# A change to a kernel

A Trainium2 kernel in raw Bass. Each change is traced through the code before it is run; then its result is given, and at the end why.

## The inputs

The reference program's inputs, by name, type and shape:

~~~text
x: float32 [8, 256, 256]
ctx_2048: float32 [8, 1601, 256]
mask_BxS2_bk0: bool [8, 1601]
L0_xattn_wq: float32 [256, 2048]
L0_xattn_wk: float32 [256, 512]
L0_xattn_wv: float32 [256, 512]
L0_xattn_wo: float32 [2048, 256]
L0_xattn_wk_ctx: float32 [256, 512]
L0_xattn_wv_ctx: float32 [256, 512]
L0_xattn_q_norm_w: float32 [128]
L0_xattn_k_norm_w: float32 [128]
L0_ffn_gate: float32 [8, 256]
L0_ffn_expert_bias: float32 [8]
L0_ffn_w1: float32 [8, 128, 256]
L0_ffn_w2: float32 [8, 256, 128]
L0_ffn_w3: float32 [8, 128, 256]
L0_ffn_shared_w1: float32 [128, 256]
L0_ffn_shared_w2: float32 [256, 128]
L0_ffn_shared_w3: float32 [128, 256]
L1_ffn_router_w: float32 [256, 8]
L1_ffn_gate_w: float32 [8, 256, 512]
L1_ffn_up_w: float32 [8, 256, 512]
L1_ffn_down_w: float32 [8, 512, 256]
~~~

## The kernel

This version passes the check below. Parts that the changes do not touch are left out, as marked.

~~~python
from contextlib import ExitStack
import concourse.bass as bass
from concourse import mybir
F32 = mybir.dt.float32
F32R = mybir.dt.float32r
BF16 = mybir.dt.bfloat16
U32 = mybir.dt.uint32
U8 = mybir.dt.uint8
ALU = mybir.AluOpType
ACT = mybir.ActivationFunctionType
AX = mybir.AxisListType
P = 128
B, L, D = 8, 256, 256
T = 1601
NH, NKV, HD = 16, 4, 128
GRP = NH // NKV
DC = D // P
TOK = B * L
NT = TOK // P
# ... lines 20 to 28 left out
E0, H0 = 8, 128
# ... lines 30 to 35 stand in the diff
        return ctx.enter_context(nc.sbuf_tensor(name, shape, dt))
    def psum(name, shape, dt=F32):
        return ctx.enter_context(nc.psum_tensor(name, shape, dt))
    def sem(name):
        sems.append(ctx.enter_context(nc.semaphore(name)))
        return sems[-1]
# ... lines 42 to 57 left out
NORM_TILES = 4
NORM_PARTS = NT // NORM_TILES
def norm_memory(sb, sem, name):
    return (sb(name + "_stats", [P, NT, 6]), sb(name + "_var_eps", [P, NT]),
            sem(name + "_stats_ready"), sem(name + "_var_ready"), sem(name + "_eps_added"), sem(name + "_rstd_ready"))
def norm_mean_var(nc, dve, x_sb, mean_var, memory, part):
    stats, _, stats_ready, var_ready, _, _ = memory
    tiles = range(part * NORM_TILES, (part + 1) * NORM_TILES)
    for t in tiles:
        nc.vector.bn_stats(stats[:, t, :], x_sb[:, t, :]).then_inc(stats_ready, 1)
    for t in tiles:
        dve.wait_ge(stats_ready, t + 1)
        nc.vector.bn_aggr(mean_var[:, t, :], stats[:, t, :]).then_inc(var_ready, 1)
def norm_rstd(nc, pool, mean_var, rstd, half, memory, part):
    _, var_eps, _, var_ready, eps_added, rstd_ready = memory
    tiles = slice(part * NORM_TILES, (part + 1) * NORM_TILES)
    pool.wait_ge(var_ready, (part + 1) * NORM_TILES)
    nc.gpsimd.tensor_scalar(var_eps[:, tiles], mean_var[:, tiles, 1], LN_EPS, 1.0, ALU.add, ALU.mult).then_inc(eps_added, 1)
    pool.wait_ge(eps_added, part + 1)
    nc.gpsimd.tensor_tensor(rstd[:, tiles], var_eps[:, tiles], half[:, 0:NORM_TILES], ALU.pow).then_inc(rstd_ready, 1)
GRAN = 1 + NKV
W1 = (2 * NKV + NH) * HD
LN_EPS, RMS_EPS = 1e-5, 1e-6
# ... lines 81 to 85 left out
    sb, _, sem = scope(ctx, nc)
# ... lines 87 to 90 left out
def self_projections(nc, x_sb, x_dram, const_loads, consts_loaded, w_dram, rope_dram, qw_dram, kw_dram, q_dram, k_dram, v_dram,
                     ctx_t_dram, ctx_w_dram, ctx_operands, mean_var, rstd, half, half_made, ident, ident_dram, sq_sum):
    wq_d, wk_d, wv_d = w_dram
    w2_hi, w2_lo, c_raw, c_hi, c_lo, c_loaded, c_hi_done, c_lo_done, w2_lo_done, _ = ctx_operands
    with ExitStack() as ctx:
        sb, psum, sem = scope(ctx, nc)
        stats = sb("stats1", [P, NT, 6])
        var_eps = sb("var_eps1", [P, NT])
# ... lines 99 to 105 left out
        xn = sb("xn1", [P, 2, D])
# ... lines 107 to 112 left out
        RB = 4
# ... lines 114 to 120 left out
        ps_t = psum("ps_t1", [P, 512])
# ... lines 122 to 125 left out
        WPIECES = W1 // 512
        x_loaded = [sem(f"x_loaded{n}") for n in range(X_PARTS)]
        w_loaded = [sem(f"w1_loaded{j}") for j in range(WPIECES)]
        ident_loaded, tab_loaded, w2_loaded = sem("ident_loaded"), sem("tab_loaded"), sem("w2_loaded")
        stats_ready, var_ready, eps_added, rstd_ready = sem("stats1s"), sem("var1s"), sem("eps1s"), sem("rstd1s")
        w_hi_done, w_lo_done, w2_hi_done = sem("w1_hi_done"), [sem(f"w1_lo_done{j}") for j in range(WPIECES)], sem("w2_hi_done")
        table_ready = sem("table_ready")
        xn_ready, xt_ready = sem("xn1_ready"), sem("xt1_ready")
# ... lines 134 to 261 left out
                def measure(t):
                    if t % X_TILES == 0:
                        dve.wait_ge(x_loaded[t // X_TILES], 16)
                    nc.vector.bn_stats(stats[:, t, :], x_sb[:, t, :]).then_inc(stats_ready, 1)
                    dve.wait_ge(stats_ready, t + 1)
                    nc.vector.bn_aggr(mean_var[:, t, :], stats[:, t, :]).then_inc(var_ready, 1)
# ... lines 268 to 290 left out
                def turn(g):
                    t, j, f = rotated(g)
                    tt = t % QT
                    which = 0 if j == 0 else 1
                    if j == 0:
                        dve.wait_ge(rms_done, t + 1)
                        if t >= 1:
                            dve.wait_ge(turned, 3 * (g - GRAN + 1))
                        nc.vector.tensor_tensor(normed[:, :].rearrange("p (h d) -> p h d", h=NKV),
                                                ps_p[:, 0, :].rearrange("p (h d) -> p h d", h=NKV),
                                                k_rms[:, t, :].unsqueeze(2).to_broadcast([P, NKV, HD]), ALU.mult).then_inc(normed_done, 1)
                        dve.wait_ge(normed_done, t + 1)
                        made = normed[:, :]
                    else:
                        dve.wait_ge(square_done, 3 * (f + 1))
                        made = ps_p[:, j, :]
                    if g >= RB:
                        dve.wait_ge(roped_done, g - RB + 1)
                    src = made.rearrange("p (h s d) -> p h s d", h=GRP, s=2)
                    dst = by_sin[:, g % RB, :].rearrange("p (h s d) -> p h s d", h=GRP, s=2)
                    for s in range(2):
                        sines = table[:, which, 1, tt, s * (HD // 2):(s + 1) * (HD // 2)]
                        nc.vector.tensor_tensor(dst[:, :, s, :], src[:, :, 1 - s, :],
                                                sines.unsqueeze(1).to_broadcast([P, GRP, HD // 2]), ALU.mult).then_inc(turned, 1)
                    nc.vector.tensor_tensor(by_cos[:, g % RB, :].rearrange("p (h d) -> p h d", h=GRP), made.rearrange("p (h d) -> p h d", h=GRP),
                                            table[:, which, 0, tt, :].unsqueeze(1).to_broadcast([P, GRP, HD]), ALU.mult).then_inc(turned, 1)
# ... lines 317 to 462 left out
    _, _, _, kq_loaded, v_loaded, wo_hi, wo_lo, first, (kq_hi, kq_lo, vv_hi, vv_lo) = operands[:9]
    w_hi, w_lo, c_raw, c_hi, c_lo, c_loaded, c_hi_done, c_lo_done, w_lo_done, _ = ctx_operands
# ... lines 465 to 468 left out
        sb, psum, sem = scope(ctx, nc)
# ... lines 470 to 482 left out
        ps_t = psum("ps_t2", [P, 2, 512])
# ... lines 484 to 755 left out
PC = 512
# ... lines 757 to 767 left out
    sb, _, sem = scope(ctx, nc)
# ... lines 769 to 788 left out
    raw_q, raw_k, _, kq_loaded = operands[:4]
# ... lines 790 to 794 left out
    _, _, raw_v, _, v_loaded = operands[:5]
    sp.dma_start(raw_v[:, :], v_dram[bass.ds(it, 1)].rearrange("a p k n -> p (a k n)")).then_inc(v_loaded, 16)
def attention(nc, q_dram, k_dram, v_dram, r_dram, x_sb, ident, ident_bf, mask_bf, ctx_operands, operands):
    _, _, _, kq_loaded, v_loaded, wo_hi, wo_lo, first, (kq_hi, kq_lo, vv_hi, vv_lo), _, q_scaled = operands
    with ExitStack() as ctx:
        sb, psum, sem = scope(ctx, nc)
        second = [sb(f"{name}_{part}1", shape, F32R) for name, shape in OPERANDS for part in ("hi", "lo")]
        q_hi, q_lo, k_hi, k_lo, v_hi, v_lo = zip(first, second)
        w2_hi, w2_lo, _, c_hi, c_lo = ctx_operands[:5]
# ... lines 804 to 811 left out
        ps_s = psum("ps_s", [P, 4, PC])
        ps_t = psum("ps_t", [P, 2, PC])
        ps_o = psum("ps_o", [P, 2, PC])
        scores_ready = sem("scores_ready")
        max_ready = sem("max_ready")
# ... lines 817 to 1162 left out
def moe_two_of_eight(nc, x_sb, norm_next, gate_dram, bias_dram, w1_dram, w3_dram, w2_dram, sw1_dram, sw3_dram, sw2_dram,
                     mean_var, rstd, half, ident, ident_bf, iota):
    with ExitStack() as ctx:
        sb, psum, sem = scope(ctx, nc)
        N = GT * P
        norm = norm_memory(sb, sem, "norm2")
# ... lines 1169 to 1173 left out
        xn = sb("xn4", [P, NT, D])
        xt = sb("xt4", [P, DC, TOK])
        score = sb("score4", [P, NT, E0])
        biased = sb("biased4", [P, NT, E0])
        best = sb("best4", [P, NT, 8])
        best_at = sb("best_at4", [P, NT, 8], U32)
# ... lines 1180 to 1198 left out
        score_exp = sb("score_exp4", [P, NT, E0])
        score_den = sb("score_den4", [P, NT, E0])
# ... lines 1201 to 1208 left out
        w_loaded = [sem(f"w4_loaded{e}") for e in range(E0)]
        sw_loaded, gate_loaded = sem("sw4_loaded"), sem("gate4_loaded")
        w_cast = sem("w4_cast")
        xn_ready, xt_ready, xt_copied = sem("xn4s"), sem("xt4s"), sem("xt4_copied")
        logits, score_exps, score_dens, scored, added = sem("logits4"), sem("score_exp4s"), sem("score_den4s"), sem("scored4"), sem("biased4s")
        maxed, indexed, idx_f = sem("best4s"), sem("best4_at"), sem("chosen4_at")
# ... lines 1215 to 1221 left out
        shared_done, summed, x_added = sem("shared4"), sem("summed4"), sem("x4_added")
        PAIRS = NT // 2
        with nc.Block() as block:
# ... lines 1225 to 1319 left out
                def choose():
                    dve.wait_ge(score_exps, 1)
                    nc.vector.tensor_scalar(score_den[:, :, :], score_exp[:, :, :], 1.0, None, ALU.add).then_inc(score_dens, 1)
                    dve.wait_ge(score_dens, 1)
                    nc.vector.reciprocal(score[:, :, :], score_den[:, :, :]).then_inc(scored, 1)
                    dve.wait_ge(scored, 1)
                    nc.vector.tensor_tensor(biased[:, :, :], score[:, :, :], bias[:, :].unsqueeze(1).to_broadcast([P, NT, E0]), ALU.add).then_inc(added, 1)
                    dve.wait_ge(added, 1)
                    for t in range(NT):
                        nc.vector.max(best[:, t, :], biased[:, t, :]).then_inc(maxed, 1)
                    dve.wait_ge(maxed, NT)
                    for t in range(NT):
                        nc.vector.max_index(best_at[:, t, :], best[:, t, :], biased[:, t, :]).then_inc(indexed, 1)
                    dve.wait_ge(indexed, NT)
                    nc.vector.tensor_copy(chosen_at[:, :, :], best_at[:, :, 0:2]).then_inc(idx_f, 1)
                    dve.wait_ge(idx_f, 1)
                    places = iota[:, 0:E0].unsqueeze(1).to_broadcast([P, NT, E0])
                    for n, (out, s) in enumerate(((first, is_first), (second, is_second))):
                        nc.vector.tensor_tensor(out[:, :, :], places, chosen_at[:, :, n:n + 1].to_broadcast([P, NT, E0]), ALU.is_equal).then_inc(s, 1)
                    dve.wait_ge(is_first, 1)
                    dve.wait_ge(is_second, 1)
                    nc.vector.tensor_tensor(chosen[:, :, :], first[:, :, :], second[:, :, :], ALU.add).then_inc(chosen_s, 1)
                    dve.wait_ge(chosen_s, 1)
                    nc.vector.tensor_tensor(weight[:, :, :], chosen[:, :, :], score[:, :, :], ALU.mult).then_inc(weighted, 1)
# ... lines 1344 to 1421 left out
            def _(pe):
                def turn(g):
                    pe.wait_ge(xn_ready, 2 * g + 2)
                    if g >= 4:
                        pe.wait_ge(xt_copied, g - 3)
                    for t in range(2):
                        for c in range(DC):
                            at = (t * DC + c) * P
                            last = nc.tensor.transpose(turned[g % 4][:, at:at + P], xn[:, 2 * g + t, c * P:c * P + P], ident[:, :])
                    last.then_inc(xt_ready, 1)
# ... lines 1432 to 1515 left out
                for k in range(STEPS0):
# ... lines 1517 to 1523 left out
# ... lines 1524 to 1530 stand in the diff
    KP = CT * P
    SL = 4
    RINGC = 4
    PIECES = [(0, 3), (3, 6), (6, 9), (9, CT)]
    with ExitStack() as ctx:
        sb, psum, sem = scope(ctx, nc)
# ... lines 1537 to 1545 left out
        xn = sb("xn5", [P, 2, D])
# ... lines 1547 to 1553 left out
        piece_sum = sb("piece_sum5", [P, 2, SL])
# ... lines 1555 to 1563 stand in the diff
        tl_first, xn_pool = sem("t5_lo_first"), sem("xn5_pool")
        mask_begun, store_begun = sem("mask5_begun"), sem("store5_begun")
        zeroed, pen_ready, scaled = sem("zeroed5"), sem("pen5s"), sem("rstd5s")
        xn_ready, xt_ready, xt_hi_done, xt_lo_done = sem("xn5s"), sem("xt5s"), sem("xt5_his"), sem("xt5_los")
# ... lines 1568 to 1573 stand in the diff
            if b < 2:
# ... lines 1575 to 1583 left out
        with nc.Block() as block:
            @block.sync
            def _(sp):
                def load_mask(b, j):
                    sp.dma_start(mask[:, j, :], mask_dram[bass.ds(b, 1), :].to_broadcast([P, T])).then_inc(m_loaded[j], 16)
                def load_t(b, x):
                    lo, hi = PIECES[x]
                    sp.dma_start(raw_t[:, lo:hi, :], ctx_t_dram[bass.ds(b * CT + lo, hi - lo)].rearrange("t p c n -> p t (c n)")).then_inc(t_loaded[x], 16)
                def load_r(b, x):
                    lo, hi = PIECES[x]
                    sp.dma_start(raw_r[:, lo:hi, :], ctx_dram[bass.ds(b, 1), lo * P:hi * P, :].rearrange("a (t p) d -> p (a t) d", p=P)).then_inc(r_loaded[x], 16)
                for x in range(4):
# ... lines 1596 to 1601 stand in the diff
                    sp.wait_ge(th_done, x + 1)
# ... lines 1603 to 1623 left out
            def _(pool):
# ... lines 1625 to 1633 left out
                def split_r(i, b, x):
# ... lines 1635 to 1638 left out
                    nc.gpsimd.tensor_tensor(r_lo[:, b % 2, lo:hi, :], raw_r[:, lo:hi, :], r_hi[:, b % 2, lo:hi, :].bitcast(F32),
                                            ALU.subtract).then_inc(rl_done, 1)
                def normalise(i, v):
                    tile = i * UB + v
# ... lines 1643 to 1648 stand in the diff
                def body(i, last):
                    for u in range(UB):
                        if exists(u + 4, last):
                            normalise(i, u + 4)
                        for x in (2 * (u % 2), 2 * (u % 2) + 1):
                            if not last:
# ... lines 1655 to 1660 stand in the diff
                body(LAST, True)
            @block.scalar
            def _(act):
# ... lines 1664 to 1669 left out
                def split_r(i, b, x):
# ... lines 1671 to 1674 left out
                    nc.scalar.activation(r_hi[:, b % 2, lo:hi, :], raw_r[:, lo:hi, :], ACT.Copy).then_inc(rh_done, 1)
                def exp(i, n, p):
                    lo, hi = cols(p)
                    if p == 0:
                        act.wait_ge(neg_max_ready, i * UB + n + 1)
                        if positive(i * UB + n - 1):
# ... lines 1681 to 1690 stand in the diff
                def high_x(i, v):
                    act.wait_ge(xt_ready, i * UB + v + 1)
                    if positive((i * UB + v - 1) * SL):
                        act.wait_ge(scores_ready, (i * UB + v - 1) * SL)
                    nc.scalar.activation(xt_hi[:, v % 2, :, :], ps_o[:, v % 2, D:2 * D].rearrange("p (c n) -> p c n", c=DC), ACT.Copy).then_inc(xt_hi_done, 1)
# ... lines 1696 to 1716 left out
                def body(i, last):
                    for u in range(UB):
                        for s in range(SL):
# ... lines 1720 to 1726 left out
                            if s % 2 == 1 and not (last and u >= 2):
# ... lines 1728 to 1733 stand in the diff
                                store_rows(i - 1, u + 2)
                body(0, False)
# ... lines 1736 to 1741 stand in the diff
            def _(dve):
                def normalise(i, v):
                    tile = bass.ds(i * UB + v, 1)
                    if positive(i * UB + v - 1):
                        dve.wait_ge(xt_ready, i * UB + v - 1)
                    nc.vector.tensor_scalar(xn[:, v % 2, :], x_sb[:, tile, :].rearrange("p a n -> p (a n)"),
# ... lines 1748 to 1781 left out
                def low(i, u, c):
# ... lines 1783 to 1787 left out
                    nc.vector.tensor_tensor(pt_lo[:, k % RINGC, 0:w], ps_t[:, k % 2, 0:w], pt_hi[:, k % RINGC, 0:w].bitcast(F32),
                                            ALU.subtract).then_inc(lo_done, 1)
                def add_x(i, u):
                    tile = bass.ds(i * UB + u, 1)
                    dve.wait_ge(inv_ready, i * UB + u + 1)
# ... lines 1793 to 1798 stand in the diff
                    nc.vector.tensor_scalar(rstd_scaled[:, tiles], rstd[:, tiles], float(D) ** -0.5, None, ALU.mult).then_inc(scaled, 1)
# ... lines 1800 to 1833 left out
                def body(i, last):
                    for u in range(UB):
                        for s in range(SL):
# ... lines 1837 to 1842 left out
                            if s == 1:
                                if positive(i * UB + u):
# ... lines 1845 to 1850 stand in the diff
                            negative_maximum(i, u + 2)
# ... lines 1852 to 1854 left out
                for i in range(1, LAST):
# ... lines 1856 to 1861 stand in the diff
                    if i * UB + v < 4:
                        pe.wait_ge(xn_ready, v + 1)
# ... lines 1864 to 1890 left out
                def transposes(i, u, c):
                    k = u * SL + c
# ... lines 1893 to 1898 stand in the diff
                def products(i, u, c):
# ... lines 1900 to 1909 left out
                    out = ps_o[:, u % 2, 0:D]
                    for n, blk in enumerate(blocks(c)):
                        p_hi, p_lo = pt_hi[:, k % RINGC, n * P:n * P + P], pt_lo[:, k % RINGC, n * P:n * P + P]
                        nc.tensor.matmul(out, p_hi, r_hi[:, b, blk, :], start=blk == 0, stop=False)
# ... lines 1914 to 1919 stand in the diff
# ... lines 1920 to 1925 left out
                def body(i, last):
                    for u in range(UB):
                        for s in range(SL):
# ... lines 1929 to 1934 stand in the diff
# ... lines 1935 to 1938 left out
# ... lines 1939 to 1955 stand in the diff
        upto = sb("upto6", [P, E1, E1])
        share = sb("share6", [P, E1])
        share_int = sb("share6_int", [P, E1])
        slots = sb("slots6", [P, E1])
        slots_upto = sb("slots_upto6", [P, E1, E1])
# ... lines 1961 to 1977 left out
# ... lines 1978 to 1989 stand in the diff
# ... lines 1990 to 1994 left out
# ... lines 1995 to 2029 stand in the diff
                                        best_f[:, :].unsqueeze(2).to_broadcast([P, NT, E1]), ALU.is_equal).then_inc(is_own, 1)
# ... lines 2031 to 2033 left out
                nc.vector.tensor_scalar(share[:, :], ps_n[:, NT * E1:], 1.0 / P, (P - 1) / (2 * P), ALU.mult, ALU.add).then_inc(shared, 1)
# ... lines 2035 to 2087 left out
                nc.vector.tensor_tensor(holds[:, :], beyond[:, :], fact[:, 0, :], ALU.add).then_inc(holds_ready, 1)
                dve.wait_ge(holds_ready, 1)
                nc.vector.tensor_scalar(write_at[:, :], holds[:, :], 1.0, None, ALU.subtract).then_inc(at_ready, 1)
                dve.wait_ge(table_ready, 1)
# ... lines 2092 to 2116 stand in the diff
                    last = nc.tensor.matmul(ps_n[:, (t + 1) * E1:].rearrange("p (n e) -> p n e", e=E1), ones_bf[:, :],
                                            onehot_bf[:, t:t + 1, :].to_broadcast([P, NT - t, E1]), start=False, stop=t == NT - 1, skip_group_check=True)
                last.then_inc(counted, 1)
                pe.wait_ge(facts_ready, 1)
                for t in range(NT):
                    if t % NORM_TILES == 0:
                        pe.wait_ge(in_lanes, t // NORM_TILES + 1)
                    last = nc.tensor.matmul(ps_f[:, :], in_lane[:, t, :], facts[:, t, :, :].rearrange("p n s -> p (n s)"), start=t == 0, stop=t == NT - 1)
# ... lines 2125 to 2142 stand in the diff
    LEAD = RING
    with ExitStack() as ctx:
        sb, psum, sem = scope(ctx, nc)
        xg = sb("xg7", [P, RING, D])
        xn = sb("xn7", [P, 2, D])
        xt = sb("xt7", [P, 2, DC, P])
# ... lines 2149 to 2160 left out
        xn_ready, xt_ready, xt_copied, gate_done, up_done = sem("xn7s"), sem("xt7s"), sem("xt7_copied"), sem("gate7"), sem("up7")
        sig_ready, silu_ready, hid_ready, ht_ready, ht_copied = sem("sig7s"), sem("silu7s"), sem("hid7s"), sem("ht7s"), sem("ht7_copied")
        y_done, made_ready = sem("y7s"), sem("made7s")
        with nc.Block() as block:
# ... lines 2165 to 2181 left out
            def _(pe):
                def turn_x(s):
# ... lines 2184 to 2188 left out
                    last.then_inc(xt_ready, 1)
                def expert(s):
                    return pe.value_load(expert_of[0:1, s:s + 1], min_val=0, max_val=E1 - 1)
                def hidden(s, e):
                    pe.wait_ge(xt_copied, s + 1)
# ... lines 2194 to 2199 stand in the diff
                        last.then_inc(done, 1)
                def turn_h(s):
# ... lines 2202 to 2204 left out
                    for c in range(HC1):
                        last = nc.tensor.transpose(ps_h[:, c * P:c * P + P], hid[:, c * P:c * P + P], ident[:, :])
                    last.then_inc(ht_ready, 1)
                def output(s, e):
# ... lines 2209 to 2221 stand in the diff
                for s in range(ESLOTS):
# ... lines 2223 to 2284 left out
def program(nc, x_dram, ctx_dram, ctx_t_dram, mask_dram, wq, wk, wv, wo, wk_ctx, wv_ctx, q_norm_w, k_norm_w,
            gate, expert_bias, w1, w3, w2, sw1, sw3, sw2, router_w, gate_w, up_w, down_w,
            ident_dram, iota_dram, upper_dram, causal_dram, rope_dram, out_dram):
    q_dram = nc.dram_tensor("q_scratch", (BG, P, GRP, L), F32).ap()
    k_dram = nc.dram_tensor("k_scratch", (BG, P, NK), F32).ap()
    v_dram = nc.dram_tensor("v_scratch", (BG, P, KB, HD), F32).ap()
    r_dram = nc.dram_tensor("r_scratch", (BG * GRP, L), F32).ap()
    x_rows = nc.dram_tensor("x_rows_scratch", (TOK, D), F32).ap()
    with ExitStack() as ctx:
        sb, _, sem = scope(ctx, nc)
        x_sb = sb("x_sb", [P, NT, D])
        ident = sb("ident", [P, P])
        ident_bf = sb("ident_bf", [P, P], BF16)
        iota = sb("iota", [P, P])
        upper_bf = sb("upper_bf", [P, P], BF16)
        ones_bf = sb("ones_bf", [P, P], BF16)
        causal_bf = sb("causal_bf", [P, PC], BF16)
        half = sb("half", [P, 64])
        mean_var = sb("mean_var", [P, NT, 2])
        rstd = sb("rstd", [P, NT])
# ... lines 2305 to 2308 left out
        with ExitStack() as context_ctx:
# ... lines 2310 to 2313 left out
            with ExitStack() as attention_ctx:
                operands = attention_operands(attention_ctx, nc)
                context_projections(nc, ctx_t_dram, k_norm_w, wo, q_dram, k_dram, v_dram, r_dram, half, ident,
                                    ((ident_bf, ident), (upper_bf, upper), (causal_bf, causal)), (consts_loaded, 48), ones_bf,
                                    sq_sum, ctx_operands, operands)
                attention(nc, q_dram, k_dram, v_dram, r_dram, x_sb, ident, ident_bf, causal_bf, ctx_operands, operands)
# ... lines 2320 to 2326 stand in the diff
        read_at = sb("read_at", [P, ESLOTS], U32)
# ... lines 2328 to 2338 stand in the diff
    import numpy as np
    import concourse.bacc as bacc
    from concourse.bass_utils import run_bass_kernel_spmd
    context = np.zeros((B, TP, D), np.float32)
# ... lines 2343 to 2356 left out
        ("ident", np.eye(P, dtype=np.float32)), ("iota", np.tile(np.arange(P, dtype=np.float32), (P, 1))),
# ... lines 2358 to 2368 left out
~~~

## The check

Each version is built for the chip and then run in the instruction-level simulator with its race detector on. The run must end, and the outputs must be finite and agree with the reference within bounds. A version can fail by a data race, a semaphore race, a deadlock, NaN or inf, wrong values, a read of memory that it has not written, or a refusal by the build. The simulator fills memory that was never written with NaN and refuses most reads of bytes that still belong to an earlier tile.

## Change 1, to the kernel above

~~~diff
--- before.py
+++ after.py
@@ -30,6 +30,7 @@
 E1, H1 = 8, 512
 HC1 = H1 // P
 ESLOTS = NT + E1 - 1
+EARLY_ROUTED = NT - 2
 def scope(ctx, nc):
     sems = []
     def sb(name, shape, dt=F32):
@@ -1524,7 +1525,11 @@
                     if k:
                         sums(k - 1)
                 sums(STEPS0 - 1)
-def memory_attention(nc, x_sb, norm, ctx_t_dram, ctx_dram, mask_dram, x_rows, rows_written, mean_var, rstd, half, ident):
+def route_operands(sb, sem):
+    return (sb("router", [P, DC, E1]), sem("router_loaded"), sb("route_mean_var", [P, NT, 2]), sb("route_rstd", [P, NT]),
+            sb("route_score", [P, NT, E1]), sb("route_best", [P, NT, 8]), sb("route_best_at", [P, NT, 8], U32))
+def memory_attention(nc, x_sb, norm, ctx_t_dram, ctx_dram, mask_dram, x_rows, rows_written, mean_var, rstd, half, ident, router_dram, route):
+    router, router_loaded, next_mean_var, next_rstd, score, best, best_at = route
     UB = 2 * QT
     NB = NT // UB
     LAST = NB - 1
@@ -1555,9 +1560,17 @@
         row_sum = sb("row_sum5", [P, 2])
         inv_row = sb("inv_row5", [P, 2])
         inv_sum = sb("inv_sum5", [P, 2])
+        stats = sb("stats8", [P, EARLY_ROUTED, 6])
+        var_eps = sb("var_eps8", [P, EARLY_ROUTED])
+        next_xn = sb("xn8", [P, 3, D])
+        next_xt = sb("xt8", [P, 2, DC, P])
+        score_exp = sb("score_exp8", [P, EARLY_ROUTED, E1])
+        score_den = sb("score_den8", [P, EARLY_ROUTED, E1])
         ps_s = psum("ps_s5", [P, SL, 512])
         ps_t = psum("ps_t5", [P, 2, 512])
         ps_o = psum("ps_o5", [P, 2, 512])
+        TAIL = NT - 4
+        AT = 384
         EARLY = NORM_PARTS - 1
         t_loaded, r_loaded, m_loaded = [sem(f"t5_loaded{x}") for x in range(4)], [sem(f"r5_loaded{x}") for x in range(4)], [sem(f"m5_loaded{j}") for j in range(2)]
         th_done, tl_done, rh_done, rl_done = sem("t5_hi"), sem("t5_lo"), sem("r5_hi"), sem("r5_lo")
@@ -1568,6 +1581,9 @@
         scores_ready, max_ready, neg_max_ready, exp_done = sem("scores5"), sem("max5"), sem("neg_max5s"), sem("exp5")
         sum_ready, recip_ready, inv_ready = sem("sum5"), sem("recip5"), sem("inv5")
         pt_ready, hi_done, lo_done, pv_done, x_added = sem("pt5"), sem("pt5_his"), sem("pt5_los"), sem("pv5"), sem("x5_added")
+        stats_ready, measured, eps_added, rooted = sem("stats8s"), sem("measured8"), sem("eps8_added"), sem("rstd8s")
+        next_xn_ready, next_xt_ready, next_xt_copied, logits = sem("xn8s"), sem("xt8s"), sem("xt8_copied"), sem("logits8")
+        score_exps, score_dens, scored, maxed, indexed = sem("score_exp8s"), sem("score_den8s"), sem("score8s"), sem("best8s"), sem("best8_at")
         def exists(n, last):
             return not (last and n >= UB)
         def wait_low(engine, b, x):
@@ -1596,6 +1612,7 @@
                     load_t(0, x)
                 for j in range(2):
                     load_mask(j, j)
+                sp.dma_start(router[:, :, :], router_dram.rearrange("(c p) e -> p c e", p=P)).then_inc(router_loaded, 16)
                 for x in range(4):
                     load_r(0, x)
                 for x in range(4):
@@ -1643,6 +1660,17 @@
                     pool.wait_ge(xt_ready, tile - 1)
                     nc.gpsimd.tensor_scalar(xn[:, v % 2, :], x_sb[:, tile, :], mean_var[:, tile, 0:1], rstd_scaled[:, tile:tile + 1],
                                             ALU.subtract, ALU.mult).then_inc(xn_pool, 1)
+                def root_next(t):
+                    pool.wait_ge(measured, t + 1)
+                    nc.gpsimd.tensor_scalar(var_eps[:, t:t + 1], next_mean_var[:, t, 1:2], LN_EPS, 1.0, ALU.add, ALU.mult).then_inc(eps_added, 1)
+                    pool.wait_ge(eps_added, t + 1)
+                    nc.gpsimd.tensor_tensor(next_rstd[:, t:t + 1], var_eps[:, t:t + 1], half[:, 0:1], ALU.pow).then_inc(rooted, 1)
+                def normalise_next(t):
+                    pool.wait_ge(rooted, t + 1)
+                    if t >= 3:
+                        pool.wait_ge(next_xt_ready, 2 * (t - 2))
+                    nc.gpsimd.tensor_scalar(next_xn[:, t % 3, :], x_sb[:, t, :], next_mean_var[:, t, 0:1], next_rstd[:, t:t + 1],
+                                            ALU.subtract, ALU.mult).then_inc(next_xn_ready, 1)
                 for x in range(4):
                     split_r(0, 0, x)
                 pool.wait_ge(scaled, 2)
@@ -1655,6 +1683,9 @@
                                 split_t(i, u // 2 + 2, x)
                             if not (last and u >= 2):
                                 split_r(i, u // 2 + 1, x)
+                            if x % 2 == 0 and 0 <= i * UB + u - 1 < EARLY_ROUTED:
+                                root_next(i * UB + u - 1)
+                                normalise_next(i * UB + u - 1)
                 body(0, False)
                 for i in range(1, LAST):
                     body(i, False)
@@ -1681,10 +1712,30 @@
                             act.wait_ge(sum_ready, i * UB + n - 1)
                     nc.scalar.activation(prob[:, n % 2, lo:hi], prob[:, n % 2, lo:hi], ACT.Exp, bias=neg_max[:, n % 4:n % 4 + 1],
                                          accum_out=piece_sum[:, n % 2, p:p + 1]).then_inc(exp_done, 1)
+                def copy_half(n, c):
+                    t, half_at = n - 3, c - 1
+                    act.wait_ge(next_xt_ready, 2 * t + c)
+                    if t >= 2:
+                        act.wait_ge(logits, t - 1)
+                    nc.scalar.activation(next_xt[:, t % 2, half_at, :], ps_t[:, (n * SL + c) % 2, AT:AT + P], ACT.Copy).then_inc(next_xt_copied, 1)
+                def score_exponential(n):
+                    act.wait_ge(logits, n - 3)
+                    nc.scalar.activation(score_exp[:, n - 4, :], ps_t[:, (n * SL) % 2, AT:AT + E1], ACT.Exp, scale=-1.0).then_inc(score_exps, 1)
+                def copy_tail(t):
+                    act.wait_ge(next_xt_ready, 2 * t + 2)
+                    act.wait_ge(logits, t - 1)
+                    nc.scalar.activation(next_xt[:, t % 2, :, :], ps_s[:, t % 2, 0:D].rearrange("p (c n) -> p c n", c=DC), ACT.Copy).then_inc(next_xt_copied, 2)
+                def score_tail(t):
+                    act.wait_ge(logits, t + 1)
+                    nc.scalar.activation(score_exp[:, t, :], ps_s[:, 2 + t % 2, 0:E1], ACT.Exp, scale=-1.0).then_inc(score_exps, 1)
                 def high(i, u, c):
                     k = u * SL + c
                     w = len(blocks(c)) * P
                     act.wait_ge(pt_ready, i * UB * SL + k + 1)
+                    if c in (1, 2) and 0 <= i * UB + u - 3 < TAIL:
+                        copy_half(i * UB + u, c)
+                    if c == 0 and 0 <= i * UB + u - 4 < TAIL:
+                        score_exponential(i * UB + u)
                     if positive(i * UB * SL + k + 1 - RINGC):
                         act.wait_ge(pv_done, i * UB * SL + k + 1 - RINGC)
                     nc.scalar.activation(pt_hi[:, k % RINGC, 0:w], ps_t[:, k % 2, 0:w], ACT.Copy).then_inc(hi_done, 1)
@@ -1728,6 +1779,10 @@
                                 split_r(i, u // 2 + 1, x)
                             if s == 2 and exists(u + 3, last):
                                 high_x(i, u + 3)
+                            if s == 3 and i * UB + u >= TAIL + 2:
+                                copy_tail(i * UB + u - 2)
+                            if s == 0 and i * UB + u == TAIL + 3:
+                                score_tail(TAIL)
                             if s == 3 and u >= 2:
                                 store_rows(i, u - 2)
                             elif s == 3 and positive(i):
@@ -1736,6 +1791,7 @@
                 for i in range(1, LAST):
                     body(i, False)
                 body(LAST, True)
+                score_tail(TAIL + 1)
                 for u in range(2, UB):
                     store_rows(LAST, u)
             @block.vector
@@ -1793,6 +1849,23 @@
                     dve.wait_ge(pv_done, (i * UB + u + 1) * SL)
                     x_t = x_sb[:, tile, :].rearrange("p a n -> p (a n)")
                     nc.vector.scalar_tensor_tensor(x_t, ps_o[:, u % 2, 0:D], inv_sum[:, u % 2:u % 2 + 1], x_t, ALU.mult, ALU.add).then_inc(x_added, 1)
+                def measure(t):
+                    dve.wait_ge(x_added, t + 1)
+                    nc.vector.bn_stats(stats[:, t, :], x_sb[:, t, :]).then_inc(stats_ready, 1)
+                    dve.wait_ge(stats_ready, t + 1)
+                    nc.vector.bn_aggr(next_mean_var[:, t, :], stats[:, t, :]).then_inc(measured, 1)
+                def choose(g):
+                    two = slice(2 * g, 2 * g + 2)
+                    dve.wait_ge(score_exps, g + 1)
+                    nc.vector.tensor_scalar(score_den[:, two, :], score_exp[:, two, :], 1.0, None, ALU.add).then_inc(score_dens, 1)
+                    dve.wait_ge(score_dens, g + 1)
+                    nc.vector.reciprocal(score[:, two, :], score_den[:, two, :]).then_inc(scored, 1)
+                    dve.wait_ge(scored, g + 1)
+                    for t in (2 * g, 2 * g + 1):
+                        nc.vector.max(best[:, t, :], score[:, t, :]).then_inc(maxed, 1)
+                    for t in (2 * g, 2 * g + 1):
+                        dve.wait_ge(maxed, t + 1)
+                        nc.vector.max_index(best_at[:, t, :], best[:, t, :], score[:, t, :]).then_inc(indexed, 1)
                 def scale_rstd(first, end):
                     dve.wait_ge(norm[-1], end)
                     tiles = slice(first * NORM_TILES, end * NORM_TILES)
@@ -1845,6 +1918,12 @@
                                     add_x(i, u - 1) if u else add_x(i - 1, UB - 1)
                                 if u % 2 == 0 and not last:
                                     penalty(i, u // 2 + 2)
+                                if 0 <= i * UB + u - 1 < EARLY_ROUTED:
+                                    measure(i * UB + u - 1)
+                            if s == 2 and u % 2 == 0 and i * UB + u >= 6:
+                                choose((i * UB + u - 6) // 2)
+                            if s == 2 and i * UB + u == NT - 1:
+                                choose(TAIL // 2 - 1)
                             if s == 2 and exists(u + 3, last):
                                 low_x(i, u + 3)
                         if exists(u + 2, last):
@@ -1856,6 +1935,8 @@
                     body(i, False)
                 body(LAST, True)
                 add_x(LAST, UB - 1)
+                choose(EARLY_ROUTED // 2 - 1)
+                dve.wait_ge(indexed, EARLY_ROUTED)
             @block.tensor
             def _(pe):
                 def transpose_x(i, v):
@@ -1893,6 +1974,10 @@
                     pe.wait_ge(exp_done, (i * UB + u) * SL + c + 1)
                     if positive(i * UB * SL + k - 1):
                         pe.wait_ge(lo_done, i * UB * SL + k - 1)
+                    if c in (1, 2) and 0 <= i * UB + u - 3 < TAIL:
+                        turn_half(i * UB + u - 3, c - 1, ps_t[:, k % 2, AT:AT + P]).then_inc(next_xt_ready, 1)
+                    if c == 0 and 0 <= i * UB + u - 4 < TAIL:
+                        route_next(i * UB + u - 4, ps_t[:, k % 2, AT:AT + E1]).then_inc(logits, 1)
                     for n, blk in enumerate(blocks(c)):
                         last = nc.tensor.transpose(ps_t[:, k % 2, n * P:n * P + P], prob[:, u % 2, blk * P:blk * P + P], ident[:, :])
                     last.then_inc(pt_ready, 1)
@@ -1914,6 +1999,21 @@
                         nc.tensor.matmul(out, p_hi, r_lo[:, b, blk, :], start=False, stop=False)
                         last = nc.tensor.matmul(out, p_lo, r_hi[:, b, blk, :], start=False, stop=blk == CT - 1)
                     last.then_inc(pv_done, 1)
+                def turn_half(t, c, out):
+                    pe.wait_ge(next_xn_ready, t + 1)
+                    return nc.tensor.transpose(out, next_xn[:, t % 3, c * P:c * P + P], ident[:, :])
+                def route_next(t, out):
+                    if t == 0:
+                        pe.wait_ge(router_loaded, 16)
+                    pe.wait_ge(next_xt_copied, 2 * t + 2)
+                    for c in range(DC):
+                        last = nc.tensor.matmul(out, next_xt[:, t % 2, c, :], router[:, c, :], start=c == 0, stop=c == DC - 1)
+                    return last
+                def turn_tail(t):
+                    pe.wait_ge(max_ready, NT * SL)
+                    for c in range(DC):
+                        last = turn_half(t, c, ps_s[:, t % 2, c * P:c * P + P])
+                    last.then_inc(next_xt_ready, 2)
                 for v in range(2):
                     transpose_x(0, v)
                 for p in range(SL):
@@ -1929,6 +2029,10 @@
                             if exists(u + (s + 2) // SL, last):
                                 transposes(i, u + (s + 2) // SL, (s + 2) % SL)
                             products(i, u, s)
+                            if s == 2 and i * UB + u >= TAIL + 2:
+                                turn_tail(i * UB + u - 2)
+                            if s == 3 and i * UB + u >= TAIL + 2:
+                                route_next(i * UB + u - 2, ps_s[:, 2 + u % 2, 0:E1]).then_inc(logits, 1)
                             if s == 2 and exists(u + 3, last):
                                 transpose_x(i, u + 3)
                             if exists(u + 2, last):
@@ -1939,17 +2043,19 @@
                 body(LAST, True)
 TO_INT = 1.5 * 2.0 ** 23
 FACTS = 4
-def route_to_slots(nc, x_sb, router_dram, weights_dram, weights, w_loaded, mean_var, rstd, half, ident, upper_bf, ones_bf, iota,
+def route_to_slots(nc, x_sb, route, weights_dram, weights, w_loaded, half, ident, upper_bf, ones_bf, iota,
                    read_at, write_at, fact, expert_of):
+    router, _, mean_var, rstd, score, best, best_at = route
+    LATE = NT - EARLY_ROUTED
+    late = slice(EARLY_ROUTED, NT)
     with ExitStack() as ctx:
         sb, psum, sem = scope(ctx, nc)
-        norm = norm_memory(sb, sem, "norm4")
-        router = sb("router6", [P, DC, E1])
-        xn = sb("xn6", [P, NT, D])
-        xt = sb("xt6", [P, 2, 2 * DC * P])
-        score = sb("score6", [P, NT, E1])
-        best = sb("best6", [P, NT, 8])
-        best_at = sb("best_at6", [P, NT, 8], U32)
+        stats = sb("stats6", [P, LATE, 6])
+        var_eps = sb("var_eps6", [P, LATE])
+        xn = sb("xn6", [P, LATE, D])
+        xt = sb("xt6", [P, LATE * DC * P])
+        score_exp = sb("score_exp6", [P, LATE, E1])
+        score_den = sb("score_den6", [P, LATE, E1])
         best_f = sb("best_f6", [P, NT])
         onehot = sb("onehot6", [P, NT, E1])
         onehot_bf = sb("onehot6_bf", [P, NT, E1], BF16)
@@ -1978,12 +2084,14 @@
         passed = sb("passed6", [P, ESLOTS, E1])
         passed_n = sb("passed_n6", [P, ESLOTS])
         passed_min = sb("passed_min6", [P, ESLOTS])
-        ps_t = psum("ps_t6", [P, 2, 512])
-        ps_l = psum("ps_l6", [P, NT * E1])
+        ps_t = psum("ps_t6", [P, LATE * DC * P])
+        ps_l = psum("ps_l6", [P, LATE * E1])
         ps_n = psum("ps_n6", [P, (NT + 1) * E1])
         ps_f = psum("ps_f6", [P, FACTS * ESLOTS])
-        router_loaded, upto_ready, tokens_made = sem("router6_loaded"), sem("upto6s"), sem("tokens6_made")
+        upto_ready, tokens_made = sem("upto6s"), sem("tokens6_made")
+        stats_ready, var_ready, eps_added, rooted = sem("stats6s"), sem("var6s"), sem("eps6_added"), sem("rstd6s")
         xn_ready, xt_ready, xt_copied, logits, scored = sem("xn6s"), sem("xt6s"), sem("xt6_copied"), sem("logits6"), sem("scored6")
+        score_exps, score_dens = sem("score_exp6s"), sem("score_den6s")
         choice_begun, maxed, indexed, idx_f = sem("choice6_begun"), sem("best6s"), sem("best6_at"), sem("best6_f")
         own_set, is_own, is_own_bf, counted = sem("own6s"), sem("onehot6s"), sem("onehot6_bfs"), sem("counted6")
         shared, share_rounded, slots_ready, upto_slots, ends = sem("share6s"), sem("share6_ints"), sem("slots6s"), sem("slots_upto6s"), sem("end6s")
@@ -1995,35 +2103,37 @@
         with nc.Block() as block:
             @block.sync
             def _(sp):
-                sp.dma_start(router[:, :, :], router_dram.rearrange("(c p) e -> p c e", p=P)).then_inc(router_loaded, 16)
-                for dst, src in zip(weights, weights_dram):
-                    sp.dma_start(dst[:, :, :, :], src.rearrange("e (c p) n -> p e c n", p=P)).then_inc(w_loaded, 16)
+                for dst, src, loaded in zip(weights, weights_dram, w_loaded):
+                    sp.dma_start(dst[:, :, :, :], src.rearrange("e (c p) n -> p e c n", p=P)).then_inc(loaded, 16)
             @block.vector
             def _(dve):
                 by_row = iota[:, 0:E1].unsqueeze(2).to_broadcast([P, E1, E1])
                 by_col = iota[:, 0:E1].unsqueeze(1).to_broadcast([P, E1, E1])
+                for t in range(LATE):
+                    nc.vector.bn_stats(stats[:, t, :], x_sb[:, EARLY_ROUTED + t, :]).then_inc(stats_ready, 1)
+                for t in range(LATE):
+                    dve.wait_ge(stats_ready, t + 1)
+                    nc.vector.bn_aggr(mean_var[:, EARLY_ROUTED + t, :], stats[:, t, :]).then_inc(var_ready, 1)
                 nc.vector.tensor_tensor(upto[:, :, :], by_col, by_row, ALU.is_le).then_inc(upto_ready, 1)
-                norm_mean_var(nc, dve, x_sb, mean_var, norm, 0)
-                for t in range(NT):
-                    if t % NORM_TILES == 0:
-                        part = t // NORM_TILES
-                        if part + 1 < NORM_PARTS:
-                            norm_mean_var(nc, dve, x_sb, mean_var, norm, part + 1)
-                        dve.wait_ge(norm[-1], part + 1)
-                    nc.vector.tensor_scalar(xn[:, t, :], x_sb[:, t, :], mean_var[:, t, 0:1], rstd[:, t:t + 1], ALU.subtract, ALU.mult).then_inc(xn_ready, 1)
+                dve.wait_ge(rooted, 1)
+                for t in range(LATE):
+                    tile = EARLY_ROUTED + t
+                    nc.vector.tensor_scalar(xn[:, t, :], x_sb[:, tile, :], mean_var[:, tile, 0:1], rstd[:, tile:tile + 1], ALU.subtract, ALU.mult).then_inc(xn_ready, 1)
                 dve.wait_ge(tokens_made, 1)
                 for n, src in enumerate((token[:, :], mean_var[:, :, 0], rstd[:, :])):
                     nc.vector.tensor_copy(own[:, :, n], src).then_inc(own_set, 1)
+                dve.wait_ge(score_exps, 1)
+                nc.vector.tensor_scalar(score_den[:, :, :], score_exp[:, :, :], 1.0, None, ALU.add).then_inc(score_dens, 1)
+                dve.wait_ge(score_dens, 1)
+                nc.vector.reciprocal(score[:, late, :], score_den[:, :, :]).then_inc(scored, 1)
                 dve.wait_ge(scored, 1)
-                dve.sem_inc(choice_begun, 1)
-                for t in range(NT):
+                for t in range(EARLY_ROUTED, NT):
                     nc.vector.max(best[:, t, :], score[:, t, :]).then_inc(maxed, 1)
-                dve.wait_ge(maxed, NT)
-                dve.sem_inc(choice_begun, 1)
-                for t in range(NT):
+                dve.wait_ge(maxed, LATE)
+                for t in range(EARLY_ROUTED, NT):
                     nc.vector.max_index(best_at[:, t, :], best[:, t, :], score[:, t, :]).then_inc(indexed, 1)
                 nc.vector.tensor_copy(own[:, :, 3], best[:, :, 0]).then_inc(own_set, 1)
-                dve.wait_ge(indexed, NT)
+                dve.wait_ge(indexed, LATE)
                 nc.vector.tensor_copy(best_f[:, :], best_at[:, :, 0]).then_inc(idx_f, 1)
                 dve.wait_ge(idx_f, 1)
                 nc.vector.tensor_tensor(onehot[:, :, :], iota[:, 0:E1].unsqueeze(1).to_broadcast([P, NT, E1]),
@@ -2092,25 +2202,17 @@
                 dve.wait_ge(at_ready, 2)
             @block.tensor
             def _(pe):
-                pe.wait_ge(router_loaded, 16)
-                def turn(g):
-                    pe.wait_ge(xn_ready, 2 * g + 2)
-                    if g >= 2:
-                        pe.wait_ge(xt_copied, g - 1)
-                    for t in range(2):
-                        for c in range(DC):
-                            last = nc.tensor.transpose(ps_t[:, g % 2, (t * DC + c) * P:(t * DC + c + 1) * P], xn[:, 2 * g + t, c * P:c * P + P], ident[:, :])
-                    last.then_inc(xt_ready, 1)
-                turn(0)
-                for g in range(NT // 2):
-                    if g + 1 < NT // 2:
-                        turn(g + 1)
-                    pe.wait_ge(xt_copied, g + 1)
-                    for t in range(2):
-                        for c in range(DC):
-                            last = nc.tensor.matmul(ps_l[:, (2 * g + t) * E1:(2 * g + t + 1) * E1], xt[:, g % 2, (t * DC + c) * P:(t * DC + c + 1) * P],
-                                                    router[:, c, :], start=c == 0, stop=c == DC - 1)
-                    last.then_inc(logits, 1)
+                pe.wait_ge(xn_ready, LATE)
+                for t in range(LATE):
+                    for c in range(DC):
+                        last = nc.tensor.transpose(ps_t[:, (t * DC + c) * P:(t * DC + c + 1) * P], xn[:, t, c * P:c * P + P], ident[:, :])
+                last.then_inc(xt_ready, 1)
+                pe.wait_ge(xt_copied, 1)
+                for t in range(LATE):
+                    for c in range(DC):
+                        last = nc.tensor.matmul(ps_l[:, t * E1:(t + 1) * E1], xt[:, (t * DC + c) * P:(t * DC + c + 1) * P],
+                                                router[:, c, :], start=c == 0, stop=c == DC - 1)
+                last.then_inc(logits, 1)
                 pe.wait_ge(is_own_bf, 1)
                 nc.tensor.matmul(ps_n[:, 0:NT * E1], upper_bf[:, :], onehot_bf[:, :, :].rearrange("p t e -> p (t e)"), start=True, stop=False, skip_group_check=True)
                 for t in range(NT):
@@ -2125,18 +2227,17 @@
                 last.then_inc(held, 1)
             @block.scalar
             def _(act):
-                for g in range(NT // 2):
-                    act.wait_ge(xt_ready, g + 1)
-                    if g >= 2:
-                        act.wait_ge(logits, g - 1)
-                    nc.scalar.activation(xt[:, g % 2, :], ps_t[:, g % 2, :], ACT.Copy).then_inc(xt_copied, 1)
-                act.wait_ge(logits, NT // 2)
-                nc.scalar.activation(score[:, :, :], ps_l[:, :].rearrange("p (t e) -> p t e", t=NT), ACT.Sigmoid).then_inc(scored, 1)
+                act.wait_ge(xt_ready, 1)
+                nc.scalar.activation(xt[:, :], ps_t[:, :], ACT.Copy).then_inc(xt_copied, 1)
+                act.wait_ge(logits, 1)
+                nc.scalar.activation(score_exp[:, :, :], ps_l[:, :].rearrange("p (t e) -> p t e", t=LATE), ACT.Exp, scale=-1.0).then_inc(score_exps, 1)
             @block.gpsimd
             def _(pool):
                 nc.gpsimd.iota(token[:, :], [[P, NT]], base=1, channel_multiplier=1, allow_small_or_imprecise_dtypes=True).then_inc(tokens_made, 1)
-                for part in range(NORM_PARTS):
-                    norm_rstd(nc, pool, mean_var, rstd, half, norm, part)
+                pool.wait_ge(var_ready, LATE)
+                nc.gpsimd.tensor_scalar(var_eps[:, :], mean_var[:, late, 1], LN_EPS, 1.0, ALU.add, ALU.mult).then_inc(eps_added, 1)
+                pool.wait_ge(eps_added, 1)
+                nc.gpsimd.tensor_tensor(rstd[:, late], var_eps[:, :], half[:, 0:LATE], ALU.pow).then_inc(rooted, 1)
 def moe_slots(nc, x_rows, rows_written, weights, out_rows, ident, read_at, write_at, fact, expert_of, w_loaded):
     gate_w, up_w, down_w = weights
     RING = 6
@@ -2194,6 +2295,8 @@
                     if s >= 1:
                         pe.wait_ge(hid_ready, s)
                     for ps, w, done in ((ps_g, gate_w, gate_done), (ps_u, up_w, up_done)):
+                        if s == 0:
+                            pe.wait_ge(w_loaded[0 if w is gate_w else 1], 16)
                         for c in range(DC):
                             last = nc.tensor.matmul(ps[:, :], xt[:, s % 2, c, :], w[:, bass.ds(e, 1), c, :].rearrange("p a n -> p (a n)"),
                                                     start=c == 0, stop=c == DC - 1)
@@ -2209,13 +2312,14 @@
                     pe.wait_ge(ht_copied, s + 1)
                     if s >= 2:
                         pe.wait_ge(made_ready, s - 1)
+                    if s == 0:
+                        pe.wait_ge(w_loaded[2], 16)
                     for c in range(HC1):
                         last = nc.tensor.matmul(ps_y[:, s % 2, 0:D], ht[:, c, :], down_w[:, bass.ds(e, 1), c, :].rearrange("p a n -> p (a n)"),
                                                 start=c == 0, stop=c == HC1 - 1)
                     last.then_inc(y_done, 1)
                 turn_x(0)
                 turn_x(1)
-                pe.wait_ge(w_loaded[0], w_loaded[1])
                 hidden(0, expert(0))
                 turn_h(0)
                 hidden(1, expert(1))
@@ -2320,7 +2424,8 @@
         norm_next = norm_memory(sb, sem, "norm3")
         moe_two_of_eight(nc, x_sb, norm_next, gate, expert_bias, w1, w3, w2, sw1, sw3, sw2, mean_var, rstd, half, ident, ident_bf, iota)
         rows_written = sem("rows_written")
-        memory_attention(nc, x_sb, norm_next, ctx_t_dram, ctx_dram, mask_dram, x_rows, rows_written, mean_var, rstd, half, ident)
+        route = route_operands(sb, sem)
+        memory_attention(nc, x_sb, norm_next, ctx_t_dram, ctx_dram, mask_dram, x_rows, rows_written, mean_var, rstd, half, ident, router_w, route)
         gate_sb = sb("gate_w", [P, E1, DC, H1])
         up_sb = sb("up_w", [P, E1, DC, H1])
         down_sb = sb("down_w", [P, E1, HC1, D])
@@ -2328,11 +2433,11 @@
         write_at = sb("write_at", [P, ESLOTS], U32)
         fact = sb("fact", [P, FACTS, ESLOTS])
         expert_of = sb("expert_of", [P, ESLOTS], U32)
-        w_loaded = sem("w6_loaded")
-        route_to_slots(nc, x_sb, router_w, (gate_w, up_w, down_w), (gate_sb, up_sb, down_sb), w_loaded, mean_var, rstd, half, ident, upper_bf, ones_bf, iota,
+        w_loaded = [sem(f"w6_loaded{n}") for n in range(3)]
+        route_to_slots(nc, x_sb, route, (gate_w, up_w, down_w), (gate_sb, up_sb, down_sb), w_loaded, half, ident, upper_bf, ones_bf, iota,
                        read_at, write_at, fact, expert_of)
         moe_slots(nc, x_rows, (rows_written, 16 * NT), (gate_sb, up_sb, down_sb), out_dram.rearrange("b l d -> (b l) d"),
-                  ident, read_at, write_at, fact, expert_of, (w_loaded, 3 * 16))
+                  ident, read_at, write_at, fact, expert_of, w_loaded)
 def kernel(x, ctx_2048, mask_BxS2_bk0, L0_xattn_wq, L0_xattn_wk, L0_xattn_wv, L0_xattn_wo, L0_xattn_wk_ctx, L0_xattn_wv_ctx,
            L0_xattn_q_norm_w, L0_xattn_k_norm_w, L0_ffn_gate, L0_ffn_expert_bias, L0_ffn_w1, L0_ffn_w2, L0_ffn_w3,
            L0_ffn_shared_w1, L0_ffn_shared_w2, L0_ffn_shared_w3, L1_ffn_router_w, L1_ffn_gate_w, L1_ffn_up_w, L1_ffn_down_w):
~~~

### Trace

1. The hunks, in diff order.
- New constant EARLY_ROUTED = NT - 2 = 14, with NT = 16.
- `route_operands`: persistent router, mean/var, rstd, score, best, best_at, and the semaphore router_loaded.
- `memory_attention` gets SBUF stats8, var_eps8, xn8 (3 slots), xt8 (2 slots), score_exp8, score_den8. TAIL = 12, AT = 384. UB = 2·QT = 4 if QT = L/P = 2, LAST = 3.
- New semaphores: stats_ready, measured, eps_added, rooted, next_xn_ready, next_xt_ready, next_xt_copied, logits, score_exps, score_dens, scored, maxed, indexed.
- sync loads the router; Pool gains `root_next`, `normalise_next`; ACT gains `copy_half`, `score_exponential`, `copy_tail`, `score_tail`; DVE gains `measure`, `choose`; PE gains `turn_half`, `route_next`, `turn_tail`.
- The half copies and early logits sit in ps_t columns 384 and up, the tail in ps_s.
- `route_to_slots` shrinks to LATE = 2 tiles, its ps_t6 becoming 512 columns and ps_l6 16. Sigmoid becomes Exp, add, reciprocal.
- w_loaded becomes three semaphores, waited for in `moe_slots`.

2. Do the borrowed ps_t columns overlap the probability transposes? PIECES gives 3 blocks for the first pieces, so c = 0, 1, 2 fill 384 columns if `blocks(c)` follows it; c = 3 would fill 512. Turns happen at c = 1 and 2, logits at c = 0, always at 384 and up. A later full-width c = 3 write waits for `lo_done` of piece c = 1. That `low` presumably follows `hi_done` (its waits are left out), and `copy_half` precedes that `high` activation on ACT. The Trainium skill states that the ScalarE queue is strict FIFO, so this chain holds. Logits matmuls run as a start/stop pair with no write between them, so the bank-wide clear of written bits harms no open group.

3. Counts of the half turns. For t = 0, n = 3: c = 1 brings next_xt_ready to 1, c = 2 to 2; `copy_half` waits for 2t + c, which is 1 then 2. For t = 11 it waits for 23 and 24. The tail increments by 2, to 26 and 28, and `copy_tail` waits for 26 and 28. `route_next(t)` waits for next_xt_copied 2t + 2: 2, 24, 26, 28. These match.

4. Slot reuse. next_xn slot t % 3 waits for next_xt_ready ≥ 2(t - 2): at t = 3 that is 2, both halves of tile 0. next_xt slot t % 2 waits for logits ≥ t - 1, so tile t - 2 has been routed. Both are closed by those waits.

5. Could Pool or PE stall for ever? Pool at n waits for `measured` n, which DVE makes at body n, s = 1, after `add_x(n - 1)`; that needs pv_done 4n from PE body n - 1. PE wants next_xn(t) at body t + 2, s = 3, while Pool produces it in body t + 1. For the tail, PE at n = 14, s = 2 wants next_xn(12), made in Pool body 13. `turn_tail` also waits for max_ready 64; the maxima of n = 15 belong to look-ahead u + 2, hence body 13, as far as the printed `negative_maximum(i, u + 2)` shows. No cycle appears in the printed lines.

6. Tail banks. t = 12 uses ps_s bank 0 for the turn and bank 2 + u % 2 = 2 for logits (n = 14, u = 2); t = 13 uses 1 and 3. `score_tail` reads bank 2 + t % 2, the same ones. The max_ready wait frees these banks if the maxima are the last score readers, whose lines are left out.

7. Now `choose(g)`: it handles tiles 2g and 2g + 1, with `dve.wait_ge(score_exps, g + 1)`. Both `score_exponential` and `score_tail` do `.then_inc(score_exps, 1)` per tile. Two tiles need 2g + 2, but the wait asks for g + 1. Is the missing part supplied by something else?

8. Early case: g = 0 runs at n = 6, s = 2 and reads tiles 0 and 1, whose exponentials precede the `high` of n = 4 and n = 5, c = 0, on ACT. DVE has by then run the `low` steps of tile 5, which consume those results, so the order holds by the FIFO chain. The middle case g = 3 at n = 12 reads tiles 6 and 7, produced at n = 10 and 11: the same cover. g = 5 at n = 15, s = 2 reads tile 11, produced at `high` of n = 15, c = 0; whether `low` of that piece precedes it is in left-out lines.

9. Last case: after `body(LAST, True)` and `add_x(LAST, UB - 1)`, DVE calls `choose(EARLY_ROUTED // 2 - 1)` = choose(6), reading score_exp tiles 12 and 13. Its wait is score_exps ≥ 7. The twelve `score_exponential` calls alone bring 12, so the value 7 is reached at tile 6 and the wait passes at once.

10. Can `add_x(15)` order tile 13? It waits for pv_done 64, from `products` at u = 3, s = 3. PE issues `route_next(13)` after that call: `if s == 3 and i * UB + u >= TAIL + 2` stands below `products(i, u, s)`. ACT's `score_tail(TAIL + 1)` waits for logits 14, hence later still, and its only signal is score_exps reaching 14. DVE waits for nothing that follows it: `score_dens`, `scored` and `maxed` are DVE's own.

11. So the DVE add on `score_exp[:, two, :]` reads tile 13's eight columns with no order against the ACT write of them. The overview page's point applies: engines are independent and synchronise only through semaphores. In time the two are close: the ACT write needs two small matmuls and one activation after pv_done 64, DVE one 256-wide PSUM operation. If DVE comes first the bytes are not yet written; if not, the pair is still unordered.

12. The remaining places. Router load: PE waits for router_loaded 16 at t = 0. `route_to_slots`: var_ready 2, rooted 1, xn_ready 2, xt_ready 1, xt_copied 1, logits 1 and indexed 2 all match their single increments. The own copies read mean_var and rstd after the `rooted` wait. Weight semaphores: `hidden` at s = 0 waits for gate and up, `output` at s = 0 for down, each at 16. The immediate scale in Exp is legal, and the PSUM tiles in `memory_attention` keep their eight banks.

13. Weighing. The under-counted wait in `choose(6)` is unordered on every schedule, so a race detector should report it whichever engine arrives first; a read of unwritten data is possible only if DVE wins. Forecast: a data race on score_exp tile 13 between ACT and DVE.

Verdict before the run: it fails with a data race (chance of passing: 4 in 100).

### Result

The version failed with a data race.

~~~text
RaceCondition: Single-core race (core 0)
WRITE(score_exp8) without proper synchronization with prior op READ(score_exp8) which is DVE instruction #4625, but this WRITE is only synchronized with DVE instructions through #4616.
Prior Instruction I-48191 : DVE TensorScalarPtr wait:S[score_exp8s]>=7 out=[dt.float32@score_den8_set+96:[[112, 128], [1, 16]]] in=[dt.float32@score_exp8_set+96:[[112, 128], [1, 16]], 1] op0=AluOpType.add reverse0=False op1=AluOpType.bypass reverse1=False apply_transpose=False is_tensor_scalar_addr=False is_scalar_tensor_tensor=False is_tensor_tensor_scan=False negate_second_output=False  update:S[score_den8s]++1
Current Instruction I-47384 : ACT Activation wait:S[logits8]>=14 out=[dt.float32@score_exp8_set+104:[[112, 128], [1, 8]]] in=[dt.float32@ps_s5_set+1536:[[2048, 128], [1, 8]], 0, -1, 0] func=ActivationFunctionType.Exp  update:S[score_exp8s]++1
~~~

## Trying a fix

Steps 7 to 11 found this: `choose(6)` is instruction #4625 waiting for score_exp8s >= 7, while the ACT write behind logits8 >= 14 is tile 13, offset 104 of the read's 96 to 111. The repair must count both tiles of every pair, 2 * g + 2, ending at 14.

~~~diff
--- before.py
+++ after.py
@@ -1857,5 +1857,5 @@
                 def choose(g):
                     two = slice(2 * g, 2 * g + 2)
-                    dve.wait_ge(score_exps, g + 1)
+                    dve.wait_ge(score_exps, 2 * g + 2)
                     nc.vector.tensor_scalar(score_den[:, two, :], score_exp[:, two, :], 1.0, None, ALU.add).then_inc(score_dens, 1)
                     dve.wait_ge(score_dens, g + 1)
~~~

Each exponential adds 1, so 2g + 2 covers both tiles, and 14 covers tile 13. The new risk is a deadlock: `choose(5)` at n = 15, s = 2 now needs 12, made by ACT in `high` of n = 15, c = 0, likely issued during body 14; `choose(g)` earlier waits for n = 2g + 5 while standing at n = 2g + 6. A hidden second fault elsewhere is the larger doubt. Chance of passing: 83 in 100.

The patched version passed the check.

The run confirms the repaired count and shows no deadlock, so ACT makes its twelfth exponential without needing `choose(5)` first. It does not show in which body ACT issues that call, which stands in left-out lines. The patched version was not run on a chip. The patch cures the fault and adds no order beyond the two tiles that each call reads. It gives up no part of the change. The waits on `score_dens`, `scored` and `maxed` already match their increments, so no other place needs mending.

## Why change 1 failed

The rule comes from the code's counts: a wait must cover each increment that the read depends on, in the unit in which the producer counts, unless another chain of waits already orders the read. For tile 13 in `choose(6)` there is no such chain. Before the change one Sigmoid wrote the scores of all tiles and raised `scored` once, so `dve.wait_ge(scored, 1)` covered the whole read.

On a chip. A chip could be harmed too: a skill page says engines synchronise only through semaphores, so DVE can read tile 13's score before it is written and choose a wrong expert (not run).

The trace in hindsight. The forecast was right, and for the right cause. Steps 7, 9 and 10 decided it, and they hold. The PSUM offset 1536 in the message is bank 3, as step 6 gave.

Steps 2, 5, 6 and 8 lean on left-out lines: the waits of `low`, `blocks`, and who reads the scores last. The pass of the patched version settles the doubts of steps 2, 5 and 6, for the simulator only. It does not settle step 8's doubt about g = 5, because the patch makes that call wait for 12 itself. No NaN is shown; the run ended with the race report.

To carry over. When a consumer handles a group of tiles while the producer increments once per tile, multiply the number of groups in the wait by the group size, unless another chain of waits orders every tile of the group. Test the last call above all, where a chain that covered the earlier calls may be missing.
